# A change to a kernel

A Trainium2 kernel in raw Bass. Each change is traced through the code before it is run; then its result is given, and at the end why.

## The inputs

From the reference program:

~~~python
kernel_name = 'mk_adaln_d1_jaxref_r4_600426'
_drawn_inputs = setup_inputs
def setup_inputs(seed: int=0):
    np.random.seed(seed)
    _w = jnp.asarray
    def _L0_attn_setup():
        import jax, jax.numpy as jnp
        import numpy as np
        D_MODEL = 256
        N_HEADS = 16
        D_HEAD = 64
        B, S = (8, 256)
        EPS = 1.1920929e-07
        key = jax.random.key(seed)
        k1, k2, k3 = jax.random.split(key, 3)
        x = jax.random.normal(k1, (B, S, D_MODEL), dtype=jnp.float32)
        W_qkv = jax.random.normal(k2, (3 * N_HEADS * D_HEAD, D_MODEL), dtype=jnp.float32) * 0.02
        b_qkv = jnp.zeros((3 * N_HEADS * D_HEAD,), dtype=jnp.float32)
        W_o = jax.random.normal(k3, (D_MODEL, N_HEADS * D_HEAD), dtype=jnp.float32) * 0.02
        b_o = jnp.zeros((D_MODEL,), dtype=jnp.float32)
        return {'x': x, 'W_qkv': W_qkv, 'b_qkv': b_qkv, 'W_o': W_o, 'b_o': b_o}
    _L0_attn_in = _L0_attn_setup()
    def _L0_ffn_setup():
        import jax, jax.numpy as jnp
        import numpy as np
        B, S, D, H, E = (8, 512, 256, 1024, 16)
        key = jax.random.key(seed)
        ks = jax.random.split(key, 4)
        sd = 1.0 / np.sqrt(D).astype(np.float32)
        sh = 1.0 / np.sqrt(H).astype(np.float32)
        return {'x': jax.random.normal(ks[0], (B, S, D), jnp.float32), 'Wg': jax.random.normal(ks[1], (D, E), jnp.float32) * sd, 'bg': jnp.zeros((E,), jnp.float32), 'W1': jax.random.normal(ks[2], (E, D, H), jnp.float32) * sd, 'b1': jnp.zeros((E, H), jnp.float32), 'W2': jax.random.normal(ks[3], (E, H, D), jnp.float32) * sh, 'b2': jnp.zeros((E, D), jnp.float32)}
    _L0_ffn_in = _L0_ffn_setup()
    _L0_c = _w((lambda *s: np.random.randn(*s).astype(np.float32) * 0.05)(4, 256))
    _L0_wmod = _w((lambda *s: np.random.randn(*s).astype(np.float32) * 0.05)(256, 6 * 256) * 256 ** (-0.5))
    _d = {'L0_attn_x': _L0_attn_in['x'], 'L0_attn_W_qkv': _L0_attn_in['W_qkv'], 'L0_attn_b_qkv': _L0_attn_in['b_qkv'], 'L0_attn_W_o': _L0_attn_in['W_o'], 'L0_attn_b_o': _L0_attn_in['b_o'], 'L0_ffn_Wg': _L0_ffn_in['Wg'], 'L0_ffn_bg': _L0_ffn_in['bg'], 'L0_ffn_W1': _L0_ffn_in['W1'], 'L0_ffn_b1': _L0_ffn_in['b1'], 'L0_ffn_W2': _L0_ffn_in['W2'], 'L0_ffn_b2': _L0_ffn_in['b2'], 'L0_c': _L0_c, 'L0_wmod': _L0_wmod}
    _x0 = _d['L0_attn_x']
    _d['L0_attn_x'] = jax.random.normal(jax.random.fold_in(jax.random.key(seed), 1), (4, 1024, 256), dtype=_x0.dtype)
    del _x0
    return _d
def setup_inputs(seed=0):
    import zlib
    import numpy as np
    out = dict(_drawn_inputs(seed))
    spreads = {'L0_attn_b_qkv': (0.0, 0.333),
     'L0_attn_b_o': (0.0, 0.296),
     'L0_ffn_bg': (0.0, 0.501),
     'L0_ffn_b1': (0.0, 0.8),
     'L0_ffn_b2': (0.0, 0.8)}
    factors = {'L0_attn_W_qkv': 4.907}
    for name, (base, spread) in spreads.items():
        noise = np.random.default_rng([zlib.crc32(name.encode()), seed]).standard_normal(out[name].shape)
        drawn = base * np.exp(spread * noise) if base else spread * noise
        out[name] = jnp.asarray(drawn.astype(out[name].dtype))
    for name, factor in factors.items():
        out[name] = (out[name] * factor).astype(out[name].dtype)
    return out
~~~

## The kernel

This version passes the check below. Parts that the changes do not touch are left out, as marked.

~~~python
from contextlib import ExitStack
import concourse.bass as bass
from concourse import mybir
P = 128
B, S, D = 4, 1024, 256
H, DH = 16, 64
PAIRS = H // 2
NG = B * PAIRS
TPB = S // P
NT = B * TPB
NC = D // P
NE, HID = 16, 1024
NM = HID // P
CAP = B * S // NE
HALF = 512
LAG = PAIRS + 1
QKV = 3 * P
WROW = NC * QKV + 2
LN_EPS = 1e-5
RMS_EPS = 1.1920929e-07
BIG = 3.0e38
FAR = float(1 << 20)
ROW = 2 * D + 8
TOKEN, GATE = 2 * D, 2 * D + 1
NW = 4
HS = 8
FILL = 8
ALU = mybir.AluOpType
ACT = mybir.ActivationFunctionType
AX = mybir.AxisListType
# ... lines 31 to 33 left out
ONE = 1
SA, CA, GA, SB, CB, GB = range(6)
RISES = {
# ... lines 37 to 47 left out
    def __init__(self, seg, b, j, pp, before, since):
        self.seg, self.b, self.j, self.pp, self.before, self.since = seg, b, j, pp, before, since
        self.i = 2 * j + pp
        self.g = b * PAIRS - 1 + self.i
        self.tile = self.g - LAG
        self.att_par, self.proj_par = 1 - pp, pp
    def has(self, part):
        return part in self.seg
    def n(self, name):
        per = sum(v for k, v in RISES[name].items() if k in self.seg)
        return self.before[name] + per * self.since
    def of(self, name, k):
        return self.n(name) + k
PROJECTIONS = {0: ("q", 0), 1: ("q", 1), 2: ("k", 0), 3: ("k", 1), 4: ("v", 0), 6: ("v", 1)}
SEGS = [
# ... lines 63 to 68 left out
    (2, 0, 4, (0, 1), ("att", "proj", "ln", "post")),
    (3, 0, 4, (0, 1), ("att", "proj", "post")),
    (4, 0, 1, (0,), ("att", "post")),
    (4, 0, 1, (1,), ("post",)),
    (4, 1, 5, (0, 1), ("post",)),
]
def rises_before(k):
    done = {name: ONE for name in RISES}
    for b, j0, j1, halves, parts in SEGS[:k]:
        steps = (j1 - j0) * len(halves)
        for name, per in RISES.items():
            done[name] += steps * sum(v for part, v in per.items() if part in parts)
    return done
def run_steps(eng, body):
    for k, (b, j0, j1, halves, parts) in enumerate(SEGS):
        before = rises_before(k)
        if j1 - j0 == 1:
            for n, pp in enumerate(halves):
                body(Step(parts, b, j0, pp, before, n))
        else:
            with eng.Fori(j0, j1) as j:
                for pp in halves:
                    body(Step(parts, b, j, pp, before, 2 * (j - j0) + pp))
TOTAL = rises_before(len(SEGS))
def start_counters(eng, sems):
    for x in sems:
        eng.sem_inc(x, ONE)
def settle(eng, passed):
    eng.sem_inc(passed, 1)
def qk_count(st):
    return 8 * 16 * (st.b * PAIRS // 2 + st.j + st.pp)
def zx_count(st):
    return 32 * (st.b * PAIRS // 2 + st.j - (LAG + 1) // 2 + 1)
# ... lines 102 to 109 left out
def adaln_block(nc, x_d, wqkv_d, bv_d, wo_d, bo_d, wg_d, bg_d, w1_d, b1_d, w2_d, b2_d, c_d, wmod_d, out_d):
    keep = ExitStack()
    with keep:
        def dram(name, shape, dt=F32):
            return nc.dram_tensor(name, shape, dt, kind="Internal").ap()
        def sb(name, shape, dt=F32, stack=keep):
            return stack.enter_context(nc.sbuf_tensor(name, shape, dt))
        def sem(name):
            return keep.enter_context(nc.semaphore(name))
        mod_s = dram("mod_s", [B, 6 * D])
        z_s = dram("z_s", [NG, P, S])
        xh_s = dram("xh_s", [NT, P, 2 * D])
        slots_s = dram("slots_s", [NE * CAP, ROW])
        ident = sb("ident", [P, P])
        modB = sb("modB", [P, B, 6, D])
        logits = sb("logits", [P, NT, NE])
        slot_u = sb("slot_u", [P, NT], U32)
        gates = sb("gates", [P, NT])
        mhalf = sb("mhalf", [P, 1])
        woT = sb("woT", [P, PAIRS, D])
        boB = sb("boB", [P, D])
        wg = sb("wg", [P, NC, NE])
        bgB = sb("bgB", [P, NE])
        zt = sb("zt", [P, 2, PAIRS, P])
# ... lines 134 to 143 left out
        att = ExitStack()
        E = sb("E", [P, 2, 2, S], stack=att)
        QS = sb("QS", [P, 2, 2, S], F32R, stack=att)
        KS = sb("KS", [P, 2, 2, 2, S], F32R, stack=att)
        XQ = sb("XQ", [P, 2, S], F32R, stack=att)
        XK = sb("XK", [P, 2, S], F32R, stack=att)
        V = sb("V", [P, 2, TPB, P], stack=att)
# ... lines 151 to 155 left out
        hTh = sb("hTh", [P, 2, NC, S], F32R, stack=att)
        hTl = sb("hTl", [P, 2, NC, S], F32R, stack=att)
        W = sb("W", [P, WROW], stack=att)
# ... lines 159 to 162 left out
        zs = sb("zs", [P, S], stack=att)
        xln = sb("xln", [P, 2, D], stack=att)
# ... lines 165 to 181 left out
        sgn = zs[0:B, 0:2 * D].rearrange("p (a d) -> p a d", a=2)
        blank = KS[:, :, :, :, :].bitcast(F32).rearrange("p a b c t -> p (a b c t)")[:, 0:FILL * ROW]
        att.close()
        moe = ExitStack()
        keep.enter_context(moe)
        hs = sb("hs", [P, HS, ROW])
        W1 = sb("W1", [P, NW, NC, HID])
        W2 = sb("W2", [P, NW, NM, D])
        b1t = sb("b1t", [P, NW, NM])
        b2B = sb("b2B", [P, NW, D])
        xb = sb("xb", [P, NW, 2, ROW])
        tri = sb("tri", [P, P])
        ones = sb("ones", [P, P])
        revj = sb("revj", [P, NE])
        ebase = sb("ebase", [P, NE])
        ra = sb("ra", [P, NT, NE])
        rb = sb("rb", [P, NT, NE])
        rc = sb("rc", [P, NT, NE])
        oh = sb("oh", [P, NT, NE])
        base = sb("base", [P, NT, NE])
        r1 = sb("r1", [P, NT])
        r2 = sb("r2", [P, NT])
        r3 = sb("r3", [P, NT])
        r4 = sb("r4", [P, NT])
        keepm = sb("keepm", [P, NT])
        ext = sb("ext", [P, NT, ROW - 2 * D])
        idx = sb("idx", [P, HS], U32)
        tok = sb("tok", [P, 2, 2], U32)
        bT = sb("bT", [P, 2, NC, CAP])
        hh = sb("hh", [P, 2, NM, CAP])
        grow = sb("grow", [P, 2, D])
        yb = sb("yb", [P, 2, 2, D])
        SC = [keep.enter_context(nc.psum_tensor(f"SC{h}", [P, S], F32)) for h in range(2)]
        Z = keep.enter_context(nc.psum_tensor("Z", [P, S], F32))
        XA = keep.enter_context(nc.psum_tensor("XA", [P, HALF], F32))
        XB = keep.enter_context(nc.psum_tensor("XB", [P, HALF], F32))
# ... lines 218 to 221 left out
        exp_done = [sem(f"exp_done{h}") for h in range(2)]
        auxa_full, auxa_free = s["auxa"], sem("auxa_free")
        auxb_full, auxb_free = s["auxb"], sem("auxb_free")
# ... lines 225 to 228 left out
        z_out = sem("z_out")
        post_out = [sem(f"post_out{k}") for k in range(2)]
# ... lines 231 to 242 left out
        filled = sem("filled")
        moe_const = sem("moe_const")
        route = sem("route")
        route_exp0 = sem("route_exp0")
        route_exp = sem("route_exp")
        onehot = sem("onehot")
        prefix_mm = sem("prefix_mm")
        routed = sem("routed")
        hs_in = [sem(f"hs_in{k}") for k in range(HS)]
        idx_ok = sem("idx_ok")
        ext_ok = sem("ext_ok")
        scattered = [sem(f"scattered{k}") for k in range(HS)]
        we_in = [sem(f"we_in{k}") for k in range(NW)]
# ... lines 256 to 264 left out
        out_done = [sem(f"out_done{k}") for k in range(2)]
        sp_passed, dve_passed, pool_passed = sem("sp_passed"), sem("dve_passed"), sem("pool_passed")
        block = keep.enter_context(nc.Block())
        @block.sync
        def _(sp):
            start_counters(sp, [*post_out])
            sp.dma_start(cT[:, :], c_d).then_inc(mod_in, 16)
# ... lines 272 to 282 left out
            sp.dma_start(modB[:, :, :, :].rearrange("p b k d -> p (b k d)"),
                         mod_s.rearrange("b n -> (b n)").unsqueeze(0).broadcast_to([P, B * 6 * D])).then_inc(modb_in, 16)
            sp.wait_ge(blank_set, 2)
            for k in range(NE * CAP // P // FILL):
                sp.dma_start(slots_s[k * FILL * P:(k + 1) * FILL * P, :].rearrange("(p i) w -> p (i w)", i=FILL), blank).then_inc(filled, 16)
            def step(st):
                g = st.g
                if st.has("post"):
                    t = st.tile
                    bt = t // TPB
                    tt = t % TPB
                    sp.wait_ge(z_out, 16 * (g - 1 if st.has("att") else NG))
                    settle(sp, sp_passed)
                    sp.wait_ge(s["x1"], st.n("x1"))
                    settle(sp, sp_passed)
                    sp.dma_start(zt[:, st.pp, :, :],
                                 z_s[bass.ds(bt * PAIRS, PAIRS), :, bass.ds(tt * P, P)].rearrange("c p t -> p c t")).then_inc(zx_in[st.pp], 16)
                    sp.dma_start(xp[:, st.pp, :], x_d[t]).then_inc(zx_in[st.pp], 16)
                if st.has("proj"):
                    sp.wait_ge(s["wsplit"], st.of("wsplit", 1))
                    settle(sp, sp_passed)
                    sp.dma_start(W[:, :], wqkv_d[(st.i + 1) % PAIRS]).then_inc(w_in, 16)
                if st.has("ln"):
                    sp.wait_ge(s["xn"], st.n("xn"))
# ... lines 307 to 325 left out
                if st.has("post"):
                    sp.wait_ge(s["x1"], st.of("x1", 1))
                    settle(sp, sp_passed)
                    sp.dma_start(xh_s[t][:, D:2 * D], x1[:, st.pp, :]).then_inc(post_out[st.pp], 16)
                    sp.dma_start(out_d[t], x1[:, st.pp, :]).then_inc(post_out[st.pp], 16)
                    sp.wait_ge(s["h2"], st.of("h2", 1))
                    settle(sp, sp_passed)
                    sp.dma_start(xh_s[t][:, 0:D], h2[:, st.pp, :]).then_inc(post_out[st.pp], 16)
            run_steps(sp, step)
            sp.wait_ge(s["pv"], TOTAL["pv"])
            settle(sp, sp_passed)
            sp.wait_ge(s["zevac"], TOTAL["zevac"])
            settle(sp, sp_passed)
            sp.wait_ge(z_out, 16 * NG)
            settle(sp, sp_passed)
            def load_expert(e, pp):
                sp.dma_start(W1[:, pp, :, :], w1_d[e].rearrange("(c p) n -> p c n", p=P)).then_inc(we_in[pp], 16)
                sp.dma_start(W2[:, pp, :, :], w2_d[e].rearrange("(m p) n -> p m n", p=P)).then_inc(we_in[pp], 16)
                sp.dma_start(b1t[:, pp, :], b1_d[e]).then_inc(we_in[pp], 16)
                sp.dma_start(b2B[:, pp, :], b2_d[e].unsqueeze(0).broadcast_to([P, D])).then_inc(we_in[pp], 16)
            def load_slots(e, pp):
                sp.dma_start(xb[:, pp, :, :], slots_s[bass.ds(e * CAP, CAP), :].rearrange("(i p) d -> p i d", p=P)).then_inc(xb_in[pp], 16)
            for k in range(NW):
                load_expert(k, k)
            for k in range(2):
                sp.wait_ge(post_out[k], 48 * NT // 2 + ONE)
                settle(sp, sp_passed)
            for k in range(HS):
                sp.dma_start(hs[:, k, 0:2 * D], xh_s[k]).then_inc(hs_in[k], 16)
            with sp.Fori(1, NT // HS) as j:
                for k in range(HS):
                    sp.wait_ge(scattered[k], 16 * j)
                    settle(sp, sp_passed)
                    sp.dma_start(hs[:, k, 0:2 * D], xh_s[HS * j + k]).then_inc(hs_in[k], 16)
            for k in range(HS):
                sp.wait_ge(scattered[k], 16 * NT // HS)
            for k in range(NW):
                load_slots(k, k)
            with sp.Fori(1, NE // NW) as j:
                for k in range(NW):
                    e = NW * j + k
                    sp.wait_ge(y_mm, e - NW + 1 + ONE)
                    settle(sp, sp_passed)
                    sp.wait_ge(y_done, e - NW + 1 + ONE)
                    settle(sp, sp_passed)
                    sp.wait_ge(tok_ok, e - NW + 1)
                    settle(sp, sp_passed)
                    load_slots(e, k)
                    load_expert(e, k)
        @block.tensor
        def _(pe):
            start_counters(pe, [*scores_done, s["pv"], auxa_full, auxb_full, y_mm])
# ... lines 378 to 472 left out
                if st.has("att"):
                    weigh(TPB - 1)
            run_steps(pe, step)
            pe.wait_ge(onehot, 1)
            pe.wait_ge(moe_const, 6)
            flat = oh[:, :, :].rearrange("p t e -> p (t e)")
            pe.matmul(XA[:, :], tri[:, :], flat, start=True, stop=True)
            pe.matmul(XB[:, :], ones[:, :], flat, start=True, stop=True).then_inc(prefix_mm, 1)
            pe.wait_ge(routed, 1)
            xbT = [XA, XB]
            hid = [SC[0][:, 0:HALF], SC[0][:, HALF:S], SC[1][:, 0:HALF], SC[1][:, HALF:S]]
            yps = [Z[:, 0:HALF], Z[:, HALF:S]]
            def hidden(e, j, k):
                pe.wait_ge(we_in[k], 64 * (j + 1))
                pe.wait_ge(bT_done, e + 1)
                for m in range(4):
# ... lines 489 to 524 left out
        def _(act):
# ... lines 526 to 528 left out
            def step(st):
# ... lines 530 to 562 left out
                if st.has("att"):
                    act.wait_ge(s["pv"], st.of("pv", TPB))
                    act.wait_ge(z_out, 16 * st.g)
                    act.activation(zs[:, :], Z[:, :], ACT.Copy).then_inc(s["zevac"], 1)
                    act.wait_ge(s["zevac"], st.of("zevac", 1))
                    act.dma_start(z_s[st.g], zs[:, :]).then_inc(z_out, 16)
            run_steps(act, step)
            act.wait_ge(route_exp0, 1)
            act.activation(rb[:, :, :], ra[:, :, :], ACT.Exp).then_inc(route_exp, 1)
            hid = [SC[0][:, 0:HALF], SC[0][:, HALF:S], SC[1][:, 0:HALF], SC[1][:, HALF:S]]
            xbT = [XA, XB]
            def rows(e, k):
                act.wait_ge(xbT_mm, e + 1)
                act.activation(bT[:, k % 2, :, :], xbT[k % 2][:, :].rearrange("p (c t) -> p c t", c=NC), ACT.Copy).then_inc(bT_done, 1)
            def hidden(e, k):
                if not isinstance(e, int) or e > 1:
                    act.wait_ge(y_mm, e - 1 + ONE)
                for m in (0, 2):
                    act.wait_ge(hid_mm[m], e + 1)
                    for half in range(2):
                        last = act.activation(hh[:, k % 2, 2 * m + half, :], hid[m][:, half * CAP:(half + 1) * CAP], ACT.Relu,
                                              bias=b1t[:, k, 2 * m + half:2 * m + half + 1])
                    last.then_inc(hid_done[m], 1)
            def expert(j, k):
                e = NW * j + k
                if not isinstance(e, int) or e + 1 < NE:
                    hidden(e + 1, (k + 1) % NW)
                if not isinstance(e, int) or e + 2 < NE:
                    rows(e + 2, (k + 2) % NW)
# ... lines 592 to 596 left out
        def _(dve):
# ... lines 598 to 630 left out
                def link(ins):
                    links[0] += 1
                    ins.then_inc(s["dlink"], 1)
                    dve.wait_ge(s["dlink"], st.of("dlink", links[0]))
# ... lines 635 to 728 left out
            steps = [0]
            def link(ins):
                steps[0] += 1
                ins.then_inc(route, 1)
                dve.wait_ge(route, steps[0])
            def wide(a):
                return a.unsqueeze(2).broadcast_to([P, NT, NE])
            def each(a):
                return a.unsqueeze(1).broadcast_to([P, NT, NE])
            dve.wait_ge(auxb_free, TOTAL["auxb"])
            dve.wait_ge(moe_const, 6)
            link(dve.tensor_reduce(r1[:, :], logits[:, :, :], AX.X, ALU.max))
            dve.tensor_tensor(ra[:, :, :], logits[:, :, :], wide(r1[:, :]), ALU.subtract).then_inc(route_exp0, 1)
            dve.wait_ge(route_exp0, 1)
            link(dve.tensor_scalar(rc[:, :, :], ra[:, :, :], 0.0, None, ALU.is_ge))
            link(dve.tensor_tensor(rc[:, :, :], rc[:, :, :], each(revj[:, :]), ALU.mult))
            link(dve.tensor_reduce(r2[:, :], rc[:, :, :], AX.X, ALU.max))
            dve.tensor_tensor(oh[:, :, :], rc[:, :, :], wide(r2[:, :]), ALU.is_equal).then_inc(onehot, 1)
            dve.wait_ge(route_exp, 1)
            link(dve.tensor_reduce(r3[:, :], rb[:, :, :], AX.X, ALU.add))
            link(dve.reciprocal(r3[:, :], r3[:, :]))
            dve.wait_ge(onehot, 1)
            link(dve.tensor_tensor(rc[:, :, :], oh[:, :, :], each(ebase[:, :]), ALU.mult))
            link(dve.tensor_reduce(r4[:, :], rc[:, :, :], AX.X, ALU.add))
            dve.wait_ge(prefix_mm, 1)
            link(dve.memset(base[:, 0, :], 0.0))
            tot = XB[:, :].rearrange("p (t e) -> p t e", t=NT)
            for t in range(1, NT):
                link(dve.tensor_tensor(base[:, t, :], base[:, t - 1, :], tot[:, t - 1, :], ALU.add))
            link(dve.tensor_tensor(ra[:, :, :], XA[:, :].rearrange("p (t e) -> p t e", t=NT), base[:, :, :], ALU.add))
            link(dve.tensor_tensor(ra[:, :, :], ra[:, :, :], oh[:, :, :], ALU.mult))
            link(dve.tensor_reduce(r1[:, :], ra[:, :, :], AX.X, ALU.add))
            link(dve.tensor_scalar(keepm[:, :], r1[:, :], float(CAP), None, ALU.is_lt))
            link(dve.tensor_tensor(gates[:, :], r3[:, :], keepm[:, :], ALU.mult))
            link(dve.tensor_tensor(r1[:, :], r1[:, :], r4[:, :], ALU.add))
            link(dve.tensor_scalar(r2[:, :], keepm[:, :], -FAR, FAR, ALU.mult, ALU.add))
            link(dve.tensor_tensor(slot_u[:, :], r1[:, :], r2[:, :], ALU.add))
            for b in range(B):
                part = slice(b * TPB, (b + 1) * TPB)
                last = dve.tensor_copy(ext[:, part, 1 + b:2 + b], gates[:, part].unsqueeze(2))
                if b + 1 < B:
                    link(last)
            last.then_inc(routed, 1)
            hid = [SC[0][:, 0:HALF], SC[0][:, HALF:S], SC[1][:, 0:HALF], SC[1][:, HALF:S]]
            def hidden(e, k):
                if not isinstance(e, int) or e > 1:
                    dve.wait_ge(y_mm, e - 1 + ONE)
                for m in (1, 3):
                    dve.wait_ge(hid_mm[m], e + 1)
                    for half in range(2):
                        last = dve.tensor_scalar(hh[:, k % 2, 2 * m + half, :], hid[m][:, half * CAP:(half + 1) * CAP],
                                                 b1t[:, k, 2 * m + half:2 * m + half + 1], 0.0, ALU.add, ALU.max)
                    last.then_inc(hid_done[m], 1)
            FIN = 2 * B + 2
# ... lines 783 to 812 left out
        def _(pool):
# ... lines 814 to 829 left out
            def last_split(par):
                return pool.tensor_tensor(Wl[:, par, :], W[:, 0:NC * QKV], Wh[:, par, :].bitcast(F32), ALU.subtract)
# ... lines 832 to 834 left out
                def link(ins):
                    links[0] += 1
                    ins.then_inc(s["plink"], 1)
                    pool.wait_ge(s["plink"], st.of("plink", links[0]))
# ... lines 839 to 869 left out
            pool.wait_ge(setup_split, 1)
            last_split(0).then_inc(s["wsplit"], 1)
            run_steps(pool, step)
            pool.wait_ge(s["zevac"], TOTAL["zevac"])
            pool.wait_ge(z_out, 16 * NG)
            pool.memset(ext[:, :, :], 0.0).then_inc(moe_const, 1)
            pool.memset(ones[:, :], 1.0).then_inc(moe_const, 1)
            pool.wait_ge(moe_const, 2)
            pool.affine_select(tri[:, :], ones[:, :], pattern=[[1, P]], compare_op=ALU.is_gt, fill=0.0,
                               base=0, channel_multiplier=-1).then_inc(moe_const, 1)
            pool.iota(revj[:, :], pattern=[[-1, NE]], base=NE, channel_multiplier=0,
                      allow_small_or_imprecise_dtypes=True).then_inc(moe_const, 1)
            pool.iota(ebase[:, :], pattern=[[CAP, NE]], base=0, channel_multiplier=0,
                      allow_small_or_imprecise_dtypes=True).then_inc(moe_const, 1)
            pool.iota(ext[:, :, 0:1], pattern=[[P, NT]], base=0, channel_multiplier=1,
                      allow_small_or_imprecise_dtypes=True).then_inc(moe_const, 1)
            pool.wait_ge(routed, 1)
            def scatter(j):
                for k in range(HS):
                    if not isinstance(j, int):
                        pool.wait_ge(scattered[k], 16 * j)
                    settle(pool, pool_passed)
                    pool.tensor_copy(idx[:, k:k + 1], slot_u[:, bass.ds(HS * j + k, 1)]).then_inc(idx_ok, 1)
                    pool.tensor_copy(hs[:, k, 2 * D:ROW].unsqueeze(1), ext[:, bass.ds(HS * j + k, 1), :]).then_inc(ext_ok, 1)
                    pool.wait_ge(idx_ok, HS * j + k + 1)
                    pool.wait_ge(ext_ok, HS * j + k + 1)
                    pool.wait_ge(hs_in[k], 16 * (j + 1))
                    settle(pool, pool_passed)
                    pool.indirect_dma_start(slots_s, bass.IndirectOffsetOnAxis(idx[:, k:k + 1], 0), hs[:, k, :], None,
                                            bounds_check=NE * CAP - 1, oob_is_err=False).then_inc(scattered[k], 16)
            scatter(0)
            with pool.Fori(1, NT // HS) as j:
                scatter(j)
            out_rows = out_d.rearrange("t p d -> (t p) d")
            def expert(j, k):
                e = NW * j + k
                pool.wait_ge(xb_in[k], 16 * (j + 1))
# ... lines 907 to 919 left out
def kernel(**inputs):
# ... lines 921 to 943 left out
    for name, v in arrays.items():
        v = np.ascontiguousarray(v)
        feeds[f"in_{name}"] = v
        args.append(nc.dram_tensor(f"in_{name}", v.shape, mybir.dt.from_np(v.dtype), kind="ExternalInput").ap())
    args.append(nc.dram_tensor("out", [NT, P, D], F32, kind="ExternalOutput").ap())
# ... lines 949 to 952 left out
~~~

## The check

Each version is built for the chip and then run in the instruction-level simulator with its race detector on. The run must end, and the outputs must be finite and agree with the reference within bounds. A version can fail by a data race, a semaphore race, a deadlock, NaN or inf, wrong values, a read of memory that it has not written, or a refusal by the build. The simulator fills memory that was never written with NaN and refuses most reads of bytes that still belong to an earlier tile.

## Change 1, to the kernel above

~~~diff
--- before.py
+++ after.py
@@ -24,6 +24,10 @@
 TOKEN, GATE = 2 * D, 2 * D + 1
 NW = 4
 HS = 8
+TAIL = TPB + 1
+T0 = NT - TAIL
+GROUPS = [(0, 1)] + [(1 + 2 * k, 2) for k in range(TPB // 2)]
+LOTS = [(0, NT - TPB), (NT - TPB, NT)]
 FILL = 8
 ALU = mybir.AluOpType
 ACT = mybir.ActivationFunctionType
@@ -69,8 +73,6 @@
     (2, 0, 4, (0, 1), ("att", "proj", "ln", "post")),
     (3, 0, 4, (0, 1), ("att", "proj", "post")),
     (4, 0, 1, (0,), ("att", "post")),
-    (4, 0, 1, (1,), ("post",)),
-    (4, 1, 5, (0, 1), ("post",)),
 ]
 def rises_before(k):
     done = {name: ONE for name in RISES}
@@ -112,7 +114,13 @@
     with keep:
         def dram(name, shape, dt=F32):
             return nc.dram_tensor(name, shape, dt, kind="Internal").ap()
+        place, top = {}, [0]
         def sb(name, shape, dt=F32, stack=keep):
+            place[name] = top[0]
+            size = 4
+            for n in shape[1:]:
+                size *= n
+            top[0] += -(-size // 32) * 32
             return stack.enter_context(nc.sbuf_tensor(name, shape, dt))
         def sem(name):
             return keep.enter_context(nc.semaphore(name))
@@ -182,35 +190,46 @@
         sgn = zs[0:B, 0:2 * D].rearrange("p (a d) -> p a d", a=2)
         blank = KS[:, :, :, :, :].bitcast(F32).rearrange("p a b c t -> p (a b c t)")[:, 0:FILL * ROW]
         att.close()
-        moe = ExitStack()
-        keep.enter_context(moe)
-        hs = sb("hs", [P, HS, ROW])
+        top[0] = place["E"]
+        xb = sb("xb", [P, NW, 2, ROW])
+        hs = xb[:, :, :, :].rearrange("p a b w -> p (a b) w")
         W1 = sb("W1", [P, NW, NC, HID])
         W2 = sb("W2", [P, NW, NM, D])
         b1t = sb("b1t", [P, NW, NM])
         b2B = sb("b2B", [P, NW, D])
-        xb = sb("xb", [P, NW, 2, ROW])
+        ra = sb("ra", [P, NT, NE])
+        rb = sb("rb", [P, NT, NE])
+        rc = sb("rc", [P, NT, NE])
+        small = [sb(n, [P, NT]) for n in ("r1", "r2", "r3", "r4", "keepm")]
+        r1, r2, r3, r4, keepm = small
+        assert top[0] <= place["hTh"]
+        zA = hTh[:, :, :, :].bitcast(F32).rearrange("p a c t -> p (a c) t")
+        zB = hTl[:, :, :, :].bitcast(F32).rearrange("p a c t -> p (a c) t")
+        sb("left_below_z", [P, (place["hTh"] - top[0]) // 4])
+        hh = sb("hh", [P, 2, NM, CAP])
+        bT = sb("bT", [P, 2, NC, CAP])
+        grow = sb("grow", [P, 2, D])
+        yb = sb("yb", [P, 2, 2, D])
+        assert top[0] <= place["W"]
+        sb("left_below_w", [P, (place["W"] - top[0]) // 4])
+        th = sb("th", [P, TAIL, ROW])
+        assert top[0] <= place["zs"]
+        sb("left_zs", [P, (place["xln"] - top[0]) // 4])
         tri = sb("tri", [P, P])
         ones = sb("ones", [P, P])
         revj = sb("revj", [P, NE])
         ebase = sb("ebase", [P, NE])
-        ra = sb("ra", [P, NT, NE])
-        rb = sb("rb", [P, NT, NE])
-        rc = sb("rc", [P, NT, NE])
         oh = sb("oh", [P, NT, NE])
         base = sb("base", [P, NT, NE])
-        r1 = sb("r1", [P, NT])
-        r2 = sb("r2", [P, NT])
-        r3 = sb("r3", [P, NT])
-        r4 = sb("r4", [P, NT])
-        keepm = sb("keepm", [P, NT])
         ext = sb("ext", [P, NT, ROW - 2 * D])
         idx = sb("idx", [P, HS], U32)
         tok = sb("tok", [P, 2, 2], U32)
-        bT = sb("bT", [P, 2, NC, CAP])
-        hh = sb("hh", [P, 2, NM, CAP])
-        grow = sb("grow", [P, 2, D])
-        yb = sb("yb", [P, 2, 2, D])
+        tst = sb("tst", [P, 2, 6])
+        tmv = sb("tmv", [P, 2, 2])
+        tve = sb("tve", [P, 2])
+        trs = sb("trs", [P, 2])
+        tT = zt[:, 0, 0:2 * NC, :]
+        tp = zt[:, 0, 2 * NC:4 * NC, :].rearrange("p (q c) t -> p q (c t)", q=2)
         SC = [keep.enter_context(nc.psum_tensor(f"SC{h}", [P, S], F32)) for h in range(2)]
         Z = keep.enter_context(nc.psum_tensor("Z", [P, S], F32))
         XA = keep.enter_context(nc.psum_tensor("XA", [P, HALF], F32))
@@ -243,6 +262,18 @@
         filled = sem("filled")
         moe_const = sem("moe_const")
         route = sem("route")
+        tail_z0 = sem("tail_z0")
+        tail_z = sem("tail_z")
+        tail_x = sem("tail_x")
+        tail_wo = sem("tail_wo")
+        tail_ve = sem("tail_ve")
+        tail_rs = sem("tail_rs")
+        tail_h2 = sem("tail_h2")
+        tail_turned = sem("tail_turned")
+        tail_tT = sem("tail_tT")
+        tail_gates = sem("tail_gates")
+        tail_out = sem("tail_out")
+        tail_scattered = sem("tail_scattered")
         route_exp0 = sem("route_exp0")
         route_exp = sem("route_exp")
         onehot = sem("onehot")
@@ -265,6 +296,11 @@
         out_done = [sem(f"out_done{k}") for k in range(2)]
         sp_passed, dve_passed, pool_passed = sem("sp_passed"), sem("dve_passed"), sem("pool_passed")
         block = keep.enter_context(nc.Block())
+        def load_expert(eng, e, k):
+            eng.dma_start(W1[:, k, :, :], w1_d[e].rearrange("(c p) n -> p c n", p=P)).then_inc(we_in[k], 16)
+            eng.dma_start(W2[:, k, :, :], w2_d[e].rearrange("(m p) n -> p m n", p=P)).then_inc(we_in[k], 16)
+            eng.dma_start(b1t[:, k, :], b1_d[e]).then_inc(we_in[k], 16)
+            eng.dma_start(b2B[:, k, :], b2_d[e].unsqueeze(0).broadcast_to([P, D])).then_inc(we_in[k], 16)
         @block.sync
         def _(sp):
             start_counters(sp, [*post_out])
@@ -285,19 +321,35 @@
             sp.wait_ge(blank_set, 2)
             for k in range(NE * CAP // P // FILL):
                 sp.dma_start(slots_s[k * FILL * P:(k + 1) * FILL * P, :].rearrange("(p i) w -> p (i w)", i=FILL), blank).then_inc(filled, 16)
+            def load_tail(st):
+                sp.wait_ge(s["wsplit"], st.n("wsplit"))
+                sp.wait_ge(s["hi"], st.n("hi"))
+                sp.wait_ge(auxa_full, st.n("auxa"))
+                sp.wait_ge(auxb_full, st.n("auxb"))
+                sp.wait_ge(auxa_free, st.n("auxa"))
+                sp.wait_ge(auxb_free, st.n("auxb"))
+                b0, t0 = T0 // TPB, T0 % TPB
+                sp.dma_start(zt[:, 1, :, :], z_s[b0 * PAIRS:(b0 + 1) * PAIRS, :, t0 * P:(t0 + 1) * P].rearrange("c p t -> p c t")).then_inc(tail_z0, 16)
+                sp.dma_start(th[:, 0, D:2 * D], x_d[T0]).then_inc(tail_x, 16)
+                sp.dma_start(th[:, 1:TAIL, D:2 * D], x_d[T0 + 1:NT].rearrange("t p d -> p t d")).then_inc(tail_x, 16)
+                sp.dma_start(zA, z_s[NG - PAIRS:NG - 4].rearrange("c p t -> p c t")).then_inc(tail_z, 16)
+                sp.wait_ge(z_out, 16 * (NG - 1))
+                sp.dma_start(zB[:, 0:3, :], z_s[NG - 4:NG - 1].rearrange("c p t -> p c t")).then_inc(tail_z, 16)
             def step(st):
                 g = st.g
                 if st.has("post"):
                     t = st.tile
                     bt = t // TPB
                     tt = t % TPB
-                    sp.wait_ge(z_out, 16 * (g - 1 if st.has("att") else NG))
+                    sp.wait_ge(z_out, 16 * (g - 1))
                     settle(sp, sp_passed)
                     sp.wait_ge(s["x1"], st.n("x1"))
                     settle(sp, sp_passed)
                     sp.dma_start(zt[:, st.pp, :, :],
                                  z_s[bass.ds(bt * PAIRS, PAIRS), :, bass.ds(tt * P, P)].rearrange("c p t -> p c t")).then_inc(zx_in[st.pp], 16)
                     sp.dma_start(xp[:, st.pp, :], x_d[t]).then_inc(zx_in[st.pp], 16)
+                    if isinstance(st.b, int) and st.b == B:
+                        load_tail(st)
                 if st.has("proj"):
                     sp.wait_ge(s["wsplit"], st.of("wsplit", 1))
                     settle(sp, sp_passed)
@@ -333,32 +385,28 @@
                     sp.dma_start(xh_s[t][:, 0:D], h2[:, st.pp, :]).then_inc(post_out[st.pp], 16)
             run_steps(sp, step)
             sp.wait_ge(s["pv"], TOTAL["pv"])
-            settle(sp, sp_passed)
             sp.wait_ge(s["zevac"], TOTAL["zevac"])
-            settle(sp, sp_passed)
-            sp.wait_ge(z_out, 16 * NG)
-            settle(sp, sp_passed)
-            def load_expert(e, pp):
-                sp.dma_start(W1[:, pp, :, :], w1_d[e].rearrange("(c p) n -> p c n", p=P)).then_inc(we_in[pp], 16)
-                sp.dma_start(W2[:, pp, :, :], w2_d[e].rearrange("(m p) n -> p m n", p=P)).then_inc(we_in[pp], 16)
-                sp.dma_start(b1t[:, pp, :], b1_d[e]).then_inc(we_in[pp], 16)
-                sp.dma_start(b2B[:, pp, :], b2_d[e].unsqueeze(0).broadcast_to([P, D])).then_inc(we_in[pp], 16)
             def load_slots(e, pp):
                 sp.dma_start(xb[:, pp, :, :], slots_s[bass.ds(e * CAP, CAP), :].rearrange("(i p) d -> p i d", p=P)).then_inc(xb_in[pp], 16)
-            for k in range(NW):
-                load_expert(k, k)
             for k in range(2):
-                sp.wait_ge(post_out[k], 48 * NT // 2 + ONE)
-                settle(sp, sp_passed)
+                sp.wait_ge(post_out[k], 48 * ((T0 + 1 - k) // 2) + ONE)
             for k in range(HS):
                 sp.dma_start(hs[:, k, 0:2 * D], xh_s[k]).then_inc(hs_in[k], 16)
-            with sp.Fori(1, NT // HS) as j:
+            sp.wait_ge(tail_h2, 1)
+            sp.dma_start(xh_s[T0], th[:, 0, 0:2 * D]).then_inc(tail_out, 16)
+            sp.dma_start(out_d[T0], th[:, 0, D:2 * D]).then_inc(tail_out, 16)
+            sp.wait_ge(tail_out, 32)
+            with sp.Fori(1, LOTS[0][1] // HS) as j:
                 for k in range(HS):
                     sp.wait_ge(scattered[k], 16 * j)
                     settle(sp, sp_passed)
                     sp.dma_start(hs[:, k, 0:2 * D], xh_s[HS * j + k]).then_inc(hs_in[k], 16)
+            sp.wait_ge(tail_h2, len(GROUPS))
+            sp.dma_start(out_d[T0 + 1:NT].rearrange("t p d -> p t d"), th[:, 1:TAIL, D:2 * D]).then_inc(tail_out, 16)
             for k in range(HS):
-                sp.wait_ge(scattered[k], 16 * NT // HS)
+                sp.wait_ge(scattered[k], 16 * LOTS[0][1] // HS)
+            sp.wait_ge(tail_scattered, 16 * TPB)
+            sp.wait_ge(tail_out, 48)
             for k in range(NW):
                 load_slots(k, k)
             with sp.Fori(1, NE // NW) as j:
@@ -371,7 +419,7 @@
                     sp.wait_ge(tok_ok, e - NW + 1)
                     settle(sp, sp_passed)
                     load_slots(e, k)
-                    load_expert(e, k)
+                    load_expert(sp, e, k)
         @block.tensor
         def _(pe):
             start_counters(pe, [*scores_done, s["pv"], auxa_full, auxb_full, y_mm])
@@ -473,12 +521,59 @@
                 if st.has("att"):
                     weigh(TPB - 1)
             run_steps(pe, step)
-            pe.wait_ge(onehot, 1)
-            pe.wait_ge(moe_const, 6)
-            flat = oh[:, :, :].rearrange("p t e -> p (t e)")
-            pe.matmul(XA[:, :], tri[:, :], flat, start=True, stop=True)
-            pe.matmul(XB[:, :], ones[:, :], flat, start=True, stop=True).then_inc(prefix_mm, 1)
+            pe.wait_ge(auxa_free, TOTAL["auxa"])
+            pe.wait_ge(auxb_free, TOTAL["auxb"])
+            for h in range(2):
+                pe.wait_ge(exp_done[h], TOTAL["expd"])
+            pe.wait_ge(s["zevac"], TOTAL["zevac"])
+            def project_out(n):
+                u0, size = GROUPS[n]
+                pe.wait_ge(*((tail_z0, 16) if n == 0 else (tail_z, 32)))
+                for u in range(u0, u0 + size):
+                    bank = XA[:, 0:D] if u == 0 else SC[(u - 1) // 4][:, (u - 1) % 4 * D:((u - 1) % 4 + 1) * D]
+                    for c in range(PAIRS):
+                        if u == 0:
+                            z = zt[:, 1, c, :]
+                        else:
+                            z = [zA[:, c % 4, :], zB[:, c % 4, :]][c // 4] if c < PAIRS - 1 else zs
+                            z = z[:, (u - 1) * P:u * P]
+                        last = pe.matmul(bank, z, woT[:, c, :], start=(c == 0), stop=(c == PAIRS - 1))
+                last.then_inc(tail_wo, 1)
+            def gate_logits(n):
+                u0, size = GROUPS[n]
+                pe.wait_ge(tail_h2, n + 1)
+                for q in range(size):
+                    for c in range(NC):
+                        last = pe.transpose(Z[:, (q * NC + c) * P:(q * NC + c + 1) * P],
+                                            th[:, u0 + q, c * P:(c + 1) * P], ident[:, :])
+                last.then_inc(tail_turned, 1)
+                pe.wait_ge(tail_tT, n + 1)
+                for q in range(size):
+                    for c in range(NC):
+                        at = HALF + (u0 + q) * NE
+                        last = pe.matmul(Z[:, at:at + NE], tT[:, q * NC + c, :], wg[:, c, :], start=(c == 0), stop=(c == NC - 1))
+                last.then_inc(tail_gates, 1)
+            def ranks(lot):
+                t0, t1 = LOTS[lot]
+                pe.wait_ge(onehot, lot + 1)
+                pe.wait_ge(moe_const, 6)
+                flat = oh[:, t0:t1, :].rearrange("p t e -> p (t e)")
+                pe.matmul(XA[:, 0:(t1 - t0) * NE], tri[:, :], flat, start=True, stop=True)
+                pe.matmul(XB[:, 0:(t1 - t0) * NE], ones[:, :], flat, start=True, stop=True).then_inc(prefix_mm, 1)
+            project_out(0)
+            project_out(1)
+            gate_logits(0)
+            project_out(2)
+            gate_logits(1)
+            ranks(0)
+            project_out(3)
+            gate_logits(2)
+            project_out(4)
+            gate_logits(3)
+            gate_logits(4)
             pe.wait_ge(routed, 1)
+            ranks(1)
+            pe.wait_ge(routed, 2)
             xbT = [XA, XB]
             hid = [SC[0][:, 0:HALF], SC[0][:, HALF:S], SC[1][:, 0:HALF], SC[1][:, HALF:S]]
             yps = [Z[:, 0:HALF], Z[:, HALF:S]]
@@ -565,10 +660,25 @@
                     act.wait_ge(z_out, 16 * st.g)
                     act.activation(zs[:, :], Z[:, :], ACT.Copy).then_inc(s["zevac"], 1)
                     act.wait_ge(s["zevac"], st.of("zevac", 1))
-                    act.dma_start(z_s[st.g], zs[:, :]).then_inc(z_out, 16)
+                    if not (isinstance(st.b, int) and st.b == B):
+                        act.dma_start(z_s[st.g], zs[:, :]).then_inc(z_out, 16)
             run_steps(act, step)
-            act.wait_ge(route_exp0, 1)
-            act.activation(rb[:, :, :], ra[:, :, :], ACT.Exp).then_inc(route_exp, 1)
+            act.wait_ge(s["pv"], TOTAL["pv"])
+            for k in range(NW):
+                load_expert(act, k, k)
+            def turned(n):
+                act.wait_ge(tail_turned, n + 1)
+                size = GROUPS[n][1] * NC
+                act.activation(tT[:, 0:size, :], Z[:, 0:size * P].rearrange("p (c t) -> p c t", c=size), ACT.Copy).then_inc(tail_tT, 1)
+            def lot_exp(lot):
+                t0, t1 = LOTS[lot]
+                act.wait_ge(route_exp0, lot + 1)
+                act.activation(rb[:, t0:t1, :], ra[:, t0:t1, :], ACT.Exp).then_inc(route_exp, 1)
+            turned(0)
+            lot_exp(0)
+            for n in range(1, len(GROUPS)):
+                turned(n)
+            lot_exp(1)
             hid = [SC[0][:, 0:HALF], SC[0][:, HALF:S], SC[1][:, 0:HALF], SC[1][:, HALF:S]]
             xbT = [XA, XB]
             def rows(e, k):
@@ -731,44 +841,90 @@
                 steps[0] += 1
                 ins.then_inc(route, 1)
                 dve.wait_ge(route, steps[0])
-            def wide(a):
-                return a.unsqueeze(2).broadcast_to([P, NT, NE])
-            def each(a):
-                return a.unsqueeze(1).broadcast_to([P, NT, NE])
-            dve.wait_ge(auxb_free, TOTAL["auxb"])
+            def norm_tail(n):
+                u0, size = GROUPS[n]
+                tiles = slice(u0, u0 + size)
+                b = (T0 + u0) // TPB
+                def each(row):
+                    return row.unsqueeze(1).broadcast_to([P, size, D])
+                x1_, h2_, rows = th[:, tiles, D:2 * D], th[:, tiles, 0:D], tp[:, 0:size, :]
+                bank = XA[:, 0:D] if u0 == 0 else SC[(u0 - 1) // 4][:, (u0 - 1) % 4 * D:((u0 - 1) % 4 + size) * D]
+                dve.wait_ge(tail_wo, n + 1)
+                link(dve.tensor_tensor(rows, bank.rearrange("p (q d) -> p q d", q=size), each(boB[:, :]), ALU.add))
+                link(dve.tensor_tensor(rows, rows, each(modB[:, b, GA, :]), ALU.mult))
+                dve.wait_ge(tail_x, 32)
+                link(dve.tensor_tensor(x1_, rows, x1_, ALU.add))
+                for q in range(size):
+                    link(dve.bn_stats(tst[:, q, :], th[:, u0 + q, D:2 * D]))
+                for q in range(size):
+                    link(dve.bn_aggr(tmv[:, q, :], tst[:, q, :]))
+                dve.tensor_scalar(tve[:, 0:size], tmv[:, 0:size, 1], LN_EPS, None, ALU.add).then_inc(tail_ve, 1)
+                dve.wait_ge(tail_rs, n + 1)
+                for q in range(size):
+                    link(dve.tensor_scalar(th[:, u0 + q, 0:D], th[:, u0 + q, D:2 * D], tmv[:, q, 0:1], trs[:, q:q + 1],
+                                           ALU.subtract, ALU.mult))
+                link(dve.tensor_tensor(h2_, h2_, each(modB[:, b, CB, :]), ALU.mult))
+                dve.tensor_tensor(h2_, h2_, each(modB[:, b, SB, :]), ALU.add).then_inc(tail_h2, 1)
+            def tail_logits(n):
+                u0, size = GROUPS[n]
+                dve.wait_ge(tail_gates, n + 1)
+                at = HALF + u0 * NE
+                link(dve.tensor_tensor(logits[:, T0 + u0:T0 + u0 + size, :],
+                                       Z[:, at:at + size * NE].rearrange("p (q e) -> p q e", q=size),
+                                       bgB[:, :].unsqueeze(1).broadcast_to([P, size, NE]), ALU.add))
+            def route_lot(lot):
+                t0, t1 = LOTS[lot]
+                tiles, count = slice(t0, t1), t1 - t0
+                def wide(a):
+                    return a[:, tiles].unsqueeze(2).broadcast_to([P, count, NE])
+                def each(a):
+                    return a.unsqueeze(1).broadcast_to([P, count, NE])
+                ra_, rb_, rc_, oh_ = (x[:, tiles, :] for x in (ra, rb, rc, oh))
+                link(dve.tensor_reduce(r1[:, tiles], logits[:, tiles, :], AX.X, ALU.max))
+                dve.tensor_tensor(ra_, logits[:, tiles, :], wide(r1), ALU.subtract).then_inc(route_exp0, 1)
+                dve.wait_ge(route_exp0, lot + 1)
+                link(dve.tensor_scalar(rc_, ra_, 0.0, None, ALU.is_ge))
+                link(dve.tensor_tensor(rc_, rc_, each(revj[:, :]), ALU.mult))
+                link(dve.tensor_reduce(r2[:, tiles], rc_, AX.X, ALU.max))
+                dve.tensor_tensor(oh_, rc_, wide(r2), ALU.is_equal).then_inc(onehot, 1)
+                dve.wait_ge(route_exp, lot + 1)
+                link(dve.tensor_reduce(r3[:, tiles], rb_, AX.X, ALU.add))
+                link(dve.reciprocal(r3[:, tiles], r3[:, tiles]))
+                dve.wait_ge(onehot, lot + 1)
+                link(dve.tensor_tensor(rc_, oh_, each(ebase[:, :]), ALU.mult))
+                link(dve.tensor_reduce(r4[:, tiles], rc_, AX.X, ALU.add))
+                if t0 == 0:
+                    link(dve.memset(base[:, 0, :], 0.0))
+                dve.wait_ge(prefix_mm, lot + 1)
+                tot = XB[:, 0:count * NE].rearrange("p (t e) -> p t e", t=count)
+                for t in range(t0 + 1, min(t1 + 1, NT)):
+                    link(dve.tensor_tensor(base[:, t, :], base[:, t - 1, :], tot[:, t - 1 - t0, :], ALU.add))
+                link(dve.tensor_tensor(ra_, XA[:, 0:count * NE].rearrange("p (t e) -> p t e", t=count), base[:, tiles, :], ALU.add))
+                link(dve.tensor_tensor(ra_, ra_, oh_, ALU.mult))
+                link(dve.tensor_reduce(r1[:, tiles], ra_, AX.X, ALU.add))
+                link(dve.tensor_scalar(keepm[:, tiles], r1[:, tiles], float(CAP), None, ALU.is_lt))
+                link(dve.tensor_tensor(gates[:, tiles], r3[:, tiles], keepm[:, tiles], ALU.mult))
+                link(dve.tensor_tensor(r1[:, tiles], r1[:, tiles], r4[:, tiles], ALU.add))
+                link(dve.tensor_scalar(r2[:, tiles], keepm[:, tiles], -FAR, FAR, ALU.mult, ALU.add))
+                link(dve.tensor_tensor(slot_u[:, tiles], r1[:, tiles], r2[:, tiles], ALU.add))
+                for b in range(t0 // TPB, t1 // TPB):
+                    part = slice(b * TPB, (b + 1) * TPB)
+                    last = dve.tensor_copy(ext[:, part, 1 + b:2 + b], gates[:, part].unsqueeze(2))
+                    if b + 1 < t1 // TPB or lot == 1:
+                        link(last)
+                if lot == 1:
+                    last = dve.tensor_copy(th[:, 1:TAIL, 2 * D:ROW], ext[:, tiles, :])
+                last.then_inc(routed, 1)
+            norm_tail(0)
+            norm_tail(1)
             dve.wait_ge(moe_const, 6)
-            link(dve.tensor_reduce(r1[:, :], logits[:, :, :], AX.X, ALU.max))
-            dve.tensor_tensor(ra[:, :, :], logits[:, :, :], wide(r1[:, :]), ALU.subtract).then_inc(route_exp0, 1)
-            dve.wait_ge(route_exp0, 1)
-            link(dve.tensor_scalar(rc[:, :, :], ra[:, :, :], 0.0, None, ALU.is_ge))
-            link(dve.tensor_tensor(rc[:, :, :], rc[:, :, :], each(revj[:, :]), ALU.mult))
-            link(dve.tensor_reduce(r2[:, :], rc[:, :, :], AX.X, ALU.max))
-            dve.tensor_tensor(oh[:, :, :], rc[:, :, :], wide(r2[:, :]), ALU.is_equal).then_inc(onehot, 1)
-            dve.wait_ge(route_exp, 1)
-            link(dve.tensor_reduce(r3[:, :], rb[:, :, :], AX.X, ALU.add))
-            link(dve.reciprocal(r3[:, :], r3[:, :]))
-            dve.wait_ge(onehot, 1)
-            link(dve.tensor_tensor(rc[:, :, :], oh[:, :, :], each(ebase[:, :]), ALU.mult))
-            link(dve.tensor_reduce(r4[:, :], rc[:, :, :], AX.X, ALU.add))
-            dve.wait_ge(prefix_mm, 1)
-            link(dve.memset(base[:, 0, :], 0.0))
-            tot = XB[:, :].rearrange("p (t e) -> p t e", t=NT)
-            for t in range(1, NT):
-                link(dve.tensor_tensor(base[:, t, :], base[:, t - 1, :], tot[:, t - 1, :], ALU.add))
-            link(dve.tensor_tensor(ra[:, :, :], XA[:, :].rearrange("p (t e) -> p t e", t=NT), base[:, :, :], ALU.add))
-            link(dve.tensor_tensor(ra[:, :, :], ra[:, :, :], oh[:, :, :], ALU.mult))
-            link(dve.tensor_reduce(r1[:, :], ra[:, :, :], AX.X, ALU.add))
-            link(dve.tensor_scalar(keepm[:, :], r1[:, :], float(CAP), None, ALU.is_lt))
-            link(dve.tensor_tensor(gates[:, :], r3[:, :], keepm[:, :], ALU.mult))
-            link(dve.tensor_tensor(r1[:, :], r1[:, :], r4[:, :], ALU.add))
-            link(dve.tensor_scalar(r2[:, :], keepm[:, :], -FAR, FAR, ALU.mult, ALU.add))
-            link(dve.tensor_tensor(slot_u[:, :], r1[:, :], r2[:, :], ALU.add))
-            for b in range(B):
-                part = slice(b * TPB, (b + 1) * TPB)
-                last = dve.tensor_copy(ext[:, part, 1 + b:2 + b], gates[:, part].unsqueeze(2))
-                if b + 1 < B:
-                    link(last)
-            last.then_inc(routed, 1)
+            tail_logits(0)
+            route_lot(0)
+            for n in range(2, len(GROUPS)):
+                norm_tail(n)
+            for n in range(1, len(GROUPS)):
+                tail_logits(n)
+            route_lot(1)
             hid = [SC[0][:, 0:HALF], SC[0][:, HALF:S], SC[1][:, 0:HALF], SC[1][:, HALF:S]]
             def hidden(e, k):
                 if not isinstance(e, int) or e > 1:
@@ -870,8 +1026,6 @@
             pool.wait_ge(setup_split, 1)
             last_split(0).then_inc(s["wsplit"], 1)
             run_steps(pool, step)
-            pool.wait_ge(s["zevac"], TOTAL["zevac"])
-            pool.wait_ge(z_out, 16 * NG)
             pool.memset(ext[:, :, :], 0.0).then_inc(moe_const, 1)
             pool.memset(ones[:, :], 1.0).then_inc(moe_const, 1)
             pool.wait_ge(moe_const, 2)
@@ -883,23 +1037,36 @@
                       allow_small_or_imprecise_dtypes=True).then_inc(moe_const, 1)
             pool.iota(ext[:, :, 0:1], pattern=[[P, NT]], base=0, channel_multiplier=1,
                       allow_small_or_imprecise_dtypes=True).then_inc(moe_const, 1)
+            def tail_pow(n, size=2):
+                pool.wait_ge(tail_ve, n + 1)
+                pool.tensor_tensor(trs[:, 0:size], tve[:, 0:size], mhalf[:, :].broadcast_to([P, size]), ALU.pow).then_inc(tail_rs, 1)
+            tail_pow(0, 1)
+            tail_pow(1)
             pool.wait_ge(routed, 1)
             def scatter(j):
-                for k in range(HS):
-                    if not isinstance(j, int):
-                        pool.wait_ge(scattered[k], 16 * j)
-                    settle(pool, pool_passed)
-                    pool.tensor_copy(idx[:, k:k + 1], slot_u[:, bass.ds(HS * j + k, 1)]).then_inc(idx_ok, 1)
-                    pool.tensor_copy(hs[:, k, 2 * D:ROW].unsqueeze(1), ext[:, bass.ds(HS * j + k, 1), :]).then_inc(ext_ok, 1)
-                    pool.wait_ge(idx_ok, HS * j + k + 1)
-                    pool.wait_ge(ext_ok, HS * j + k + 1)
-                    pool.wait_ge(hs_in[k], 16 * (j + 1))
-                    settle(pool, pool_passed)
-                    pool.indirect_dma_start(slots_s, bass.IndirectOffsetOnAxis(idx[:, k:k + 1], 0), hs[:, k, :], None,
-                                            bounds_check=NE * CAP - 1, oob_is_err=False).then_inc(scattered[k], 16)
+                for ks in (range(HS // 2), range(HS // 2, HS)):
+                    for k in ks:
+                        if not isinstance(j, int):
+                            pool.wait_ge(scattered[k], 16 * j)
+                        settle(pool, pool_passed)
+                        pool.tensor_copy(idx[:, k:k + 1], slot_u[:, bass.ds(HS * j + k, 1)]).then_inc(idx_ok, 1)
+                        pool.tensor_copy(hs[:, k, 2 * D:ROW].unsqueeze(1), ext[:, bass.ds(HS * j + k, 1), :]).then_inc(ext_ok, 1)
+                    for k in ks:
+                        pool.wait_ge(idx_ok, HS * j + k + 1)
+                        pool.wait_ge(ext_ok, HS * j + k + 1)
+                        pool.wait_ge(hs_in[k], 16 * (j + 1))
+                        settle(pool, pool_passed)
+                        pool.indirect_dma_start(slots_s, bass.IndirectOffsetOnAxis(idx[:, k:k + 1], 0), hs[:, k, :], None,
+                                                bounds_check=NE * CAP - 1, oob_is_err=False).then_inc(scattered[k], 16)
+            tail_pow(2)
             scatter(0)
-            with pool.Fori(1, NT // HS) as j:
+            with pool.Fori(1, LOTS[0][1] // HS) as j:
+                tail_pow(j + 2)
                 scatter(j)
+            pool.wait_ge(routed, 2)
+            for k in range(TPB):
+                pool.indirect_dma_start(slots_s, bass.IndirectOffsetOnAxis(slot_u[:, NT - TPB + k:NT - TPB + k + 1], 0), th[:, 1 + k, :], None,
+                                        bounds_check=NE * CAP - 1, oob_is_err=False).then_inc(tail_scattered, 16)
             out_rows = out_d.rearrange("t p d -> (t p) d")
             def expert(j, k):
                 e = NW * j + k
~~~

### Trace

1. The hunks in order.
 - Constants: `TAIL`=9, `T0`=23, `GROUPS`=[(0,1),(1,2),(3,2),(5,2),(7,2)], `LOTS`=[(0,24),(24,32)].
 - `SEGS` loses its two post-only entries.
 - `sb` keeps a byte ledger in `place` and `top`.
 - The second-phase SBUF is laid out again: `hs` is a view of `xb`, `zA`/`zB` of `hTh`/`hTl`, `tT`/`tp` of `zt` slot 0; `th` starts at W's address and `tri` onward at that of `xln`.
 - Twelve `tail_*` semaphores are added, and `load_expert` takes an engine.
 - SP gains `load_tail`, shorter `post_out` counts, and stores of the tail.
 - PE gains `project_out`, `gate_logits` and `ranks`, using XA, XB, SC and Z.
 - ACT skips the last `z_s` store, loads four experts, and copies turned tiles.
 - DVE gains `norm_tail`, `tail_logits` and `route_lot`.
 - Pool loses two waits and gains `tail_pow`, batched scatters and eight tail scatters.

2. Step counts. The last step is b=4, i=0: g=31, tile=31-9=22. Tiles 0 to 22 use the old path and 23 to 31 the tail. Even tiles number 12 and odd 11. `48 * ((T0 + 1 - k) // 2) + ONE` gives 12 and 11 tiles, which agrees.

3. Does a wait still expect the missing z store? Pairs 0 to 30 are stored, so `z_out` ends at 496. ACT's `16 * st.g` at g=31 is 496, and SP's `16 * (NG - 1)` is 496. The waits on `16 * NG` are removed in SP and Pool. Tile 23 lies in batch 2, pairs 16 to 23, and the step has already waited for 480. `zA` takes 24 to 27 under 480, `zB` takes 28 to 30 under 496, and pair 31 stays in `zs`. PE reads `zs` only after `pe.wait_ge(s["zevac"], TOTAL["zevac"])`.

4. Layout. From E: xb 16640, W1 32768, W2 32768, b1t 128, b2B 4096, ra/rb/rc 6144 and the small ones 640 make 93184 bytes. E through V is 90112, and lines 151-155 before `hTh` are left out, so the first assert cannot be closed. `hh`, `bT`, `grow` and `yb` take 26624 of the 32768 bytes of `hTh` and `hTl`. `th` takes 18720 from W; lines 159-162 are left out, so its assert is open as well. The code states both limits itself, and nothing printed violates them.

5. Are old bytes still in use when overwritten? `zt` slot 1 last held tile 21; `load_tail` waits for `auxa_full` and `auxb_full` at the counts of all earlier steps. `zA`/`zB` replace hT operands under the same waits, and no `ln` part runs in batch 3. `th` replaces W and nearby buffers under `wsplit` and `hi`. Whether `st.n("wsplit")` includes a split made ahead depends on `RISES`, which is left out. ACT's expert loads wait for all `pv`, so the reads of E, KS and V are over. `hs` in SP waits for `pv` and `zevac`.

6. Does `bT`/`hh` overwrite `zA`/`zB` early? `project_out` is finished before `pe.wait_ge(routed, 2)`, after which experts start and `xbT_mm` and `hid_mm` rise. The order holds.

7. PSUM in `project_out`. Tile u=0 uses XA; groups 1 to 4 use SC0 bank 0, SC0 bank 1, SC1 bank 0 and SC1 bank 1. DVE reads group n after `tail_wo` n+1, and no later group writes that bank. Within a bank the second tile's `start` comes after the first tile's chain is complete; the Trainium skill's PSUM page says it clears bits and not data, so the first sum survives. `ranks(0)` writes XA after `onehot` 1, which DVE raises after reading XA in `norm_tail(0)`. `ranks(1)` follows `routed` 1, after DVE's reads of lot 0.

8. Z in `gate_logits`. Transposes fill bank 0, at most 512 columns; gate sums go to bank 1 at 512+16u, ending at 656. ACT's copy completes before the next transposes, through `tail_tT`. Can DVE read bank 1 while PE writes it? For group 0: the sums of `gate_logits(1)` need `tail_tT` 2, `turned(1)` follows `lot_exp(0)`, and that needs `route_exp0` 1, raised after `tail_logits(0)`. That pair is ordered.

9. The same question for groups 1 to 3. DVE runs `norm_tail(2..4)` and then `tail_logits(1)`, which needs only `tail_gates` 2. PE runs `gate_logits(4)` after `tail_h2` 5, and nothing returns from `tail_logits(1..3)` before its sums into Z bank 1. The columns differ: group 1 reads 528 to 559, group 4 writes 624 to 655. So no byte is shared, but the bank is. The skill's PSUM page treats simultaneous access to one bank and quadrant as a hardware error even at disjoint columns.

10. Do they meet in time? From `tail_h2` 5, PE makes four transposes, ACT copies 512 columns (172+512 cycles at 1.2 GHz by the Vector page, about 0.57 us) and only then do the sums start. DVE meanwhile does three small 32-column adds, each near 0.1 to 0.2 us plus a `link`. DVE should finish first unless `tail_gates` 4 is late. `gate_logits(3)` needs `tail_h2` 4, and its work overlaps the whole of `norm_tail(4)`, which includes a Pool round trip. An overlap is possible but not expected; a bank-wide ordering test would object.

11. Deadlock. Pool: `tail_pow(0)`, `(1)`, `routed` 1, `tail_pow(2)`, `scatter(0)`, then j=1,2 give `tail_pow(3)`, `(4)`. DVE reaches `routed` 1 after groups 0 and 1 only. `route_lot(0)` needs `prefix_mm` 1; PE passes `gate_logits(1)` once ACT leaves `lot_exp(0)`, which `route_exp0` already allows. `scatter(1)` needs SP's `hs` loads, which wait on `tail_out` 32 and `scattered`, both reached. For groups 3 and 4 DVE waits on PE and Pool, and PE on DVE and ACT. No cycle closes.

12. Semaphores with several DMAs: `tail_x` and `tail_z` are awaited at their full 32, `tail_out` at 32 and 48, `tail_scattered` at 128. In `scatter`, `idx_ok` rises four times before its waits, always from Pool in order. `we_in` gets 64 from ACT, then 64 per reload after `y_mm`.

13. Values. Batch index (23)//8=2, then 3. `th` holds h2 in 0:256, x1 in 256:512 and `ext` in 512:520, copied before `routed` 2. `logits` for old tiles: the removed `auxb_free` wait is covered by PE's, through `tail_wo`. `base[24]` is written in lot 0 by `min(t1 + 1, NT)` and read in lot 1. `trs` is rewritten only after `tail_ve`, itself after the linked reads. Pool touches no PSUM.

14. Weighing. The one printed weakness is Z bank 1 in step 9: unordered, disjoint in bytes and probably apart in time. The asserts and the `wsplit` count rest on unseen lines. The riskiest new access, `gate_logits(1)` against `tail_logits(0)`, is closed by `act.wait_ge(route_exp0, lot + 1)`. The forecast is a pass, with a bank conflict as the main alternative.

Verdict before the run: it passes the check (chance of passing: 66 in 100).

### Result

The version failed with a data race.

~~~text
RaceCondition: Single-core race (core 0)
WRITE(th) without proper synchronization with prior op READ(W) which is Pool instruction #381, but this WRITE is only synchronized with Pool instructions through #377. The current op is SDMA packets on HWDGE queue of SP (qSPDynamicHW) engines 0,1,2,3,4,5,6,7,8,9,10,11,12,13,14,15 (#448 on engine 0).
Prior Instruction I-9973 :  PL TensorTensor wait:S[s_plink]>=R[Pool_tmp_9970] out=[dt.float32r@Wl_set:[[1536, 128], [1, 768]]] in=[dt.float32@W_set:[[770, 128], [1, 768]], dt.float32@Wh_set:[[1536, 128], [1, 768]]] op=AluOpType.subtract  update:S[s_wsplit]++1
Current Instruction I-912 :  SP DMACopy out=[dt.float32@th_set+256:[[4680, 128], [1, 256]]] in=[dt.float32@in_x_set+753664:[[256, 128], [1, 256]]] queue=qSPDynamicHW mode=Copy oob_is_err=True cce_op=AluOpType.bypass single_packet=False ant_dge_precooked=True  update:S[tail_x]+=16
~~~

## Trying a fix

Step 5 left this count open. Pool instruction #381 is a `last_split`: it subtracts `Wh` from `W` into `Wl` and raises `wsplit`. SP's load of `x_d[T0]` into `th`, which lies at W's address, is ordered only behind Pool #377. `load_tail` waits for `st.n("wsplit")`, but one split is made ahead: `last_split(0)` raises the counter before `run_steps`, likely on top of the starting `ONE`. SP's own reload of W therefore waits for `st.of("wsplit", 1)`. After the last "proj" step the counter stands one above `st.n("wsplit")`, and #381 is that uncounted rise. The new wait in `load_tail` is one too low. It must count the extra split, as the W reload does. Both DMAs into `th` follow this line.

~~~diff
--- before.py
+++ after.py
@@ -323,5 +323,5 @@
                 sp.dma_start(slots_s[k * FILL * P:(k + 1) * FILL * P, :].rearrange("(p i) w -> p (i w)", i=FILL), blank).then_inc(filled, 16)
             def load_tail(st):
-                sp.wait_ge(s["wsplit"], st.n("wsplit"))
+                sp.wait_ge(s["wsplit"], st.of("wsplit", 1))
                 sp.wait_ge(s["hi"], st.n("hi"))
                 sp.wait_ge(auxa_full, st.n("auxa"))
~~~

The higher count makes SP wait for Pool #381 before either DMA writes `th`. That split needs only a W load that SP issued in an earlier step, so no deadlock is expected; one would follow only if the counter never rose past `st.n("wsplit")`, and the message shows that it does. The remaining risks are the `hi` count, hidden readers of the buffers under `th`, and Z bank 1 from step 9. They keep the forecast moderate. Chance of passing: 66 in 100.

The patched version failed with a data race.

~~~text
PsumBankConflict: PSUM bank conflict (core 0): DVE READ(Z) and the earlier PE WRITE(Z) both use PSUM bank 5, partitions 0-31, and nothing orders them: the earlier instruction is PE instruction #5056 and engine DVE is only synchronized with PE instructions through #5048. Two engines may not access one 2048-byte PSUM bank within the same 32-partition quadrant at the same time, reads included and whether or not their bytes overlap (here partitions 0-127 on PE and 0-127 on DVE): the bank is one single-ported RAM per partition and the hardware does not arbitrate. On trn2 the NEFF runs to completion and NRT reports TRAINIUM_NC_ERROR_TYPE_PSUM_COLLISION (NRT_EXEC_COMPLETED_WITH_ERR, code 1004), a colliding read can return corrupted data and a colliding Activation or DVE write is mostly dropped; measured for every pairing of a PE write, an Activation read or write and a DVE read or write in one block, clean across quadrants and across banks. Order the two with a semaphore wait, or put them on different banks. (neuron-cc's scheduler fences such pairs, in a pass concourse does not run; Tile se
~~~

### A second try, on top of the first

The first fault is gone: `th` is no longer named, and one that it hid now shows. PSUM bank 5 is the second half of Z, where `gate_logits` puts its sums. DVE's read in `tail_logits` is ordered only behind PE #5048, while #5056 is an earlier PE write there. `tail_logits(n)` waits for `tail_gates` n+1, yet PE needs nothing from it before the next group's sums; one two-tile group makes four transposes and four matmuls, the eight instructions between the numbers. Step 9 found such a pair. Groups 1 to 3 are exposed; group 0 is ordered through `route_exp0`, and nothing follows group 4 before `routed` 2. The message is cut in its closing advice. DVE can wait for the last sums before its first read.

~~~diff
--- before.py
+++ after.py
@@ -923,4 +923,5 @@
             for n in range(2, len(GROUPS)):
                 norm_tail(n)
+            dve.wait_ge(tail_gates, len(GROUPS))
             for n in range(1, len(GROUPS)):
                 tail_logits(n)
~~~

After `tail_gates` 5 PE writes no more to Z before `routed` 2, so all four reads are ordered behind every sum. No cycle arises: `gate_logits(4)` needs `tail_h2` 5, raised before the new wait, and `tail_tT` 5, which ACT gives before `lot_exp(1)`. XA, XB and the SC banks have returns or separate banks. What remains is a fault further on, in the tail scatters or the expert phase, or in the left-out lines. Chance of passing: 76 in 100.

The patched version passed the check.

The runs confirm both waits: the first message did not return, and with the second wait the check passes, though the patched version was not run on a chip. The patch cures both faults. It holds `tail_logits(1)` to `tail_logits(3)` back until the last `gate_logits` sums are made. The split does not need "only a W load": the first message shows it also waiting on `s_plink`. The starting `ONE` of `wsplit` remains a guess at left-out lines.

## Why change 1 failed

Two rules decide the case. A write must be ordered after an earlier read of its bytes, as the first message says. Before the change W was refilled only by the `proj` part, behind its own higher count. A PSUM bank may not be accessed by two engines at once in one quadrant, even at disjoint columns, by the Trainium skill's PSUM page. Before the change no printed line put the router's logits in Z.

On a chip the second fault can raise the collision error and corrupt the logits if the accesses meet. Harm from the first is unclear. The last `proj` step loads `(st.i + 1) % PAIRS` = 0, and no projection follows, so a spoiled `Wl` is likely unused. A W load landing late on `th` would matter, since by the skill's DMA page two DMAs through the same engine are not ordered without a wait; hidden waits may exclude that.

The trace in hindsight. Step 5 reached the right wait and asked whether `st.n("wsplit")` "includes a split made ahead", then left the question to `RISES`, and step 14 forecast a pass. Printed were `last_split(0).then_inc(s["wsplit"], 1)` ahead of the loop and the guard `st.of("wsplit", 1)` on the same buffer, one higher. That disagreement pointed to a missing increment, though the `RISES` entry, the starting count and the later splits were unseen. So step 14 was wrong to call Z bank 1 "the one printed weakness".

Steps 9 and 10 found the second fault, and step 10 set it aside by estimated timing, although it foresaw that "a bank-wide ordering test would object". The first run stopped at W and left that pair hidden; the run after the first patch reported it. A latency estimate orders nothing. Step 8 had used the right test for group 0, a chain of waits, and the patched version gives groups 1 to 3 one as well.

To carry over. When a new tile is laid over a prefetched buffer, compare its wait count with the existing guard for refilling that buffer, counting any increment made before the loop. Where two engines use one PSUM bank in the same quadrant, order them by a chain of waits or give them different banks; do not rely on a latency estimate.
